# Rescheduling of layer 1's finishing steps within the row-pair loop

A Trainium2 kernel in raw Bass, reviewed for correctness before it was run.

## The reference

~~~python
import numpy as np
import jax
import jax.numpy as jnp
def _softmax(x, axis=-1):
    return jax.nn.softmax(x, axis=axis)
def _gelu(x):
    return jax.nn.gelu(x, approximate=True)
def _silu(x):
    return jax.nn.silu(x)
def _sigmoid(x):
    return jax.nn.sigmoid(x)
def _layernorm(x, axis=-1, eps=1e-05):
    m = jnp.mean(x, axis=axis, keepdims=True)
    v = jnp.var(x, axis=axis, keepdims=True)
    return (x - m) / jnp.sqrt(v + eps)
def _scatter_add(tgt, idx, src, axis=0):
    return tgt.at[idx].add(src)
def _segment_sum(src, seg, n):
    return jax.ops.segment_sum(src, seg, n)
kernel_name = 'mk_adj_resnorm_d2_adj_r2_402dfb'
def setup_inputs(seed: int=0):
    np.random.seed(seed)
    _w = jnp.asarray
    def _rec_inputs():
        import jax
        import jax.numpy as jnp
        _gk = jax.random.key(seed)
        x = -0.0005207 + 1.001 * jax.random.normal(jax.random.fold_in(_gk, 1), (8192, 128), jnp.float32)
        _a = jax.random.bernoulli(jax.random.fold_in(_gk, 2), 0.000976562, (8192, 8192))
        _a = jnp.logical_or(_a, jnp.swapaxes(_a, -1, -2))
        _a = jnp.logical_or(_a, jnp.eye(8192, dtype=bool))
        _af = _a.astype(jnp.float32)
        _af = _af * jax.random.uniform(jax.random.fold_in(_gk, 3), (8192, 8192), jnp.float32, 0.05, 1)
        adj = _af
        return (x, adj)
    x, adj = _rec_inputs()
    def _L0_gnn_setup():
        import jax, jax.numpy as jnp
        import numpy as np
        N = 8192
        F_IN = 128
        F_OUT = 128
        key = jax.random.key(seed)
        k1, k2, k3, k4 = jax.random.split(key, 4)
        x = jax.random.normal(k1, (N, F_IN), dtype=jnp.float32)
        adj = jax.random.uniform(k2, (N, N), dtype=jnp.float32)
        bound = 1.0 / np.sqrt(2 * F_IN)
        W = jax.random.uniform(k3, (F_OUT, 2 * F_IN), minval=-bound, maxval=bound, dtype=jnp.float32)
        b = jax.random.uniform(k4, (F_OUT,), minval=-bound, maxval=bound, dtype=jnp.float32)
        return {'x': x, 'adj': adj, 'W': W, 'b': b}
    _L0_gnn_all = _L0_gnn_setup()
    _L0_gnn_in = {k: v for k, v in _L0_gnn_all.items() if k in ('W', 'b')}
    del _L0_gnn_all
    def _L1_gnn_setup():
        import jax, jax.numpy as jnp
        import numpy as np
        N = 4096
        IN_DIM = 128
        OUT_DIM = 128
        EDGE_P = 0.002
        key = jax.random.key(seed)
        k1, k2, k3, k4 = jax.random.split(key, 4)
        H = jax.random.normal(k1, (N, IN_DIM), dtype=jnp.float32)
        A = (jax.random.uniform(k2, (N, N)) < EDGE_P).astype(jnp.float32)
        limit = np.sqrt(6.0 / (IN_DIM + OUT_DIM)).astype(np.float32)
        W = jax.random.uniform(k3, (OUT_DIM, IN_DIM), minval=-limit, maxval=limit, dtype=jnp.float32)
        bound = 1.0 / np.sqrt(IN_DIM)
        b = jax.random.uniform(k4, (OUT_DIM,), minval=-bound, maxval=bound, dtype=jnp.float32)
        return {'H': H, 'A': A, 'W': W, 'b': b}
    _L1_gnn_all = _L1_gnn_setup()
    _L1_gnn_in = {k: v for k, v in _L1_gnn_all.items() if k in ('W', 'b')}
    del _L1_gnn_all
    return {'x': x, 'adj': adj, 'L0_gnn_W': _L0_gnn_in['W'], 'L0_gnn_b': _L0_gnn_in['b'], 'L1_gnn_W': _L1_gnn_in['W'], 'L1_gnn_b': _L1_gnn_in['b']}
def reference(x, adj, L0_gnn_W, L0_gnn_b, L1_gnn_W, L1_gnn_b):
    import jax
    import jax.numpy as jnp
    def _L0_gnn_ref(x, adj, W, b):
        import jax, jax.numpy as jnp
        import numpy as np
        N = 8192
        F_IN = 128
        F_OUT = 128
        neigh = adj @ x
        W_self = W[:, :F_IN]
        W_neigh = W[:, F_IN:]
        return x @ W_self.T + neigh @ W_neigh.T + b
    def _L1_gnn_ref(H, A, W, b):
        import jax, jax.numpy as jnp
        import numpy as np
        N = 4096
        IN_DIM = 128
        OUT_DIM = 128
        EDGE_P = 0.002
        n = A.shape[0]
        A_t = A + jnp.eye(n, dtype=A.dtype)
        D = A_t.sum(axis=1)
        D_inv = jnp.where(D > 0, D ** (-0.5), jnp.zeros_like(D))
        A_norm = D_inv[:, None] * A_t * D_inv[None, :]
        HW = H @ W.T + b
        return jax.nn.relu(A_norm @ HW)
    x = _layernorm(x + _L0_gnn_ref(x, adj, L0_gnn_W, L0_gnn_b), axis=-1)
    x = _layernorm(x + _L1_gnn_ref(x, adj, L1_gnn_W, L1_gnn_b), axis=-1)
    return x
_drawn_inputs = setup_inputs
def setup_inputs(seed=0):
    import zlib
    import numpy as np
    out = dict(_drawn_inputs(seed))
    spreads = {}
    factors = {}
    for name, (base, spread) in spreads.items():
        noise = np.random.default_rng([zlib.crc32(name.encode()), seed]).standard_normal(out[name].shape)
        drawn = base * np.exp(spread * noise) if base else spread * noise
        out[name] = jnp.asarray(drawn.astype(out[name].dtype))
    for name, factor in factors.items():
        out[name] = (out[name] * factor).astype(out[name].dtype)
    return out
~~~

## The kernel before

This version passed the check below.

~~~python
import concourse.bass as bass
from concourse import mybir
from contextlib import ExitStack, nullcontext
P = 128
F = 128
MB = 512
KC = MB // P
SB = 4
RAW = 4
HALF = KC // 2
RING = 4
EPS = 1e-5
TINY = 1.2e-38
def two_layers(nc, tiles, x_t, w0_t, w1_t, b0, b1, eye, out):
    fp32, fp32r = mybir.dt.float32, mybir.dt.float32r
    ALU, ACT = mybir.AluOpType, mybir.ActivationFunctionType
    N = x_t.shape[1]
    NB = N // MB
    NS = NB // SB
    HALVES = 2 * NB
    XLOADS = RAW
    XCOLS = N // XLOADS
    LAST = F - 1
    ROWS1 = [(0, 0, 1), (0, 1, SB), (1, 0, 1), (1, 1, SB)] + [(s, 0, SB) for s in range(2, NS)]
    FIRST = HALVES // 2
    def row_tiles(s):
        return NB + SB * s
    def base1(s):
        return sum(SB * row_tiles(t) for t in range(s))
    def late_rows(s):
        return sum(SB * t for t in range(s))
    def row_halves(s):
        order = [(None, q) for q in range(FIRST)]
        order += [(u, q) for u in range(s) for q in range(2 * SB)]
        order += [(None, q) for q in range(FIRST, HALVES)]
        return [(k, u, q) for k, (u, q) in enumerate(order)]
    def column(q):
        return (q // 2 - SB) % NB
    def releases(s, r):
        return late_rows(s) + r * s + (SB * (s - 1) + r)
    PAIRS = [(0, 1), (1, NB // 2)]
    BASE2 = base1(NS)
    USUAL = dict(add=0, turn=1, low=3, fetch=4, norm=5, scale=7, g=8, round=9, split=10)
    EARLY = dict(add=0, turn=1, fetch=2, norm=2, low=3, g=4, scale=5, round=5, split=6)
    FINISH = dict(add=1, turn=3, relu=7, residual=7, scale=9)
    def pair_halves(first):
        order = [(0, q) for q in range(2 * SB)] + [(1, q) for q in range(2 * SB)]
        if first:
            order = order[:2 * SB - 2] + order[2 * SB:2 * SB + 2] + order[2 * SB - 2:2 * SB] + order[2 * SB + 2:]
        return [(k, row, q) for k, (row, q) in enumerate(order)]
    def finish_steps(first, k, pair):
        steps = []
        for name, after in FINISH.items():
            if first:
                if k == 2 * SB + 2 + after:
                    steps.append((name, 0))
            elif k % (2 * SB) == after % (2 * SB):
                steps.append((name, pair * 2 + k // (2 * SB) - 1 - after // (2 * SB)))
        return steps[::-1]
    LEFT0 = [name for name, after in FINISH.items() if 4 * SB <= 2 * SB + 2 + after and after < 2 * SB]
    LEFT_LAST = [name for name, after in FINISH.items() if after >= 2 * SB]
    def span(eng, lo, hi):
        return nullcontext(lo) if hi - lo == 1 else eng.Fori(lo, hi)
    x1_spill = nc.dram_tensor("x1_spill", (NB, P, KC * F), fp32, kind="Internal").ap()
    low_spill = nc.dram_tensor("low_spill", (NB, P, MB), fp32, kind="Internal").ap()
    out_v = out.rearrange("(i c p) f -> i p c f", c=KC, p=P)
    ctx = ExitStack()
    with ctx:
        def sb(name, shape, dt=fp32):
            return ctx.enter_context(nc.sbuf_tensor(name, shape, dt))
        def pb(name):
            return ctx.enter_context(nc.psum_tensor(name, [P, MB], fp32))
        def sem(name):
            return ctx.enter_context(nc.semaphore(name))
        z_hi = sb("z_hi", [P, NB, KC, F], fp32r)
        z_lo = sb("z_lo", [P, NB, KC, F], fp32r)
        g_hi = sb("g_hi", [P, NB, KC, F], fp32r)
        g_lo = sb("g_lo", [P, NB, KC, F], fp32r)
        raw = sb("raw", [P, RAW, KC * MB])
        a_hi = sb("a_hi", [P, RING, HALF, MB], fp32r)
        a_lo = sb("a_lo", [P, RING, HALF, MB], fp32r)
        acc_t = sb("acc_t", [P, MB])
        feat = sb("feat", [P, KC * F])
        x1 = sb("x1", [P, KC, F])
        h = sb("h", [P, KC, F])
        wide = sb("wide", [P, KC * F])
        low = sb("low", [P, MB])
        ws_t = sb("ws_t", [P, F])
        w1_sb = sb("w1_sb", [P, F])
        ident = sb("ident", [P, P])
        ident_r = sb("ident_r", [P, P], fp32r)
        averager = sb("averager", [P, P])
        not_last = sb("not_last", [P, 1])
        b1_bc = sb("b1_bc", [P, F])
        b0_col = sb("b0_col", [P, 1])
        b0_last = sb("b0_last", [P, 1])
        stats = sb("stats", [P, KC, 6])
        mean_var = sb("mean_var", [P, KC, 2])
        deg = sb("deg", [P, KC])
        deg_pos = sb("deg_pos", [P, KC])
        pow_in = sb("pow_in", [P, 2 * KC])
        pow_out = sb("pow_out", [P, 2 * KC])
        minus_half = sb("minus_half", [P, 2 * KC])
        dinv = sb("dinv", [P, NB * KC])
        wn_t = feat[:, 0:F]
        g_raw = wide[:, :].rearrange("p (c f) -> p c f", c=KC)
        x1_back = z_hi[:, :, :, :].bitcast(fp32)
        low_back = z_lo[:, :, :, :].bitcast(fp32).rearrange("p j c f -> p j (c f)")
        relu_v = feat[:, :].rearrange("p (c f) -> p c f", c=KC)
        acc0 = pb("acc0")
        acc1 = pb("acc1")
        acc2 = pb("acc2")
        ps_tr = pb("ps_tr")
        ps_hw = pb("ps_hw")
        ps_mean = pb("ps_mean")
        ps_late = [pb(f"ps_late{n}") for n in range(2)]
        ps_z = [*ps_late, ps_tr, ps_hw]
        tr_v = ps_tr[:, :].rearrange("p (c f) -> p c f", c=KC)
        hw_v = ps_hw[:, :].rearrange("p (c f) -> p c f", c=KC)
        s_const = sem("const_loaded")
        s_b0 = sem("b0_loaded")
        s_fill = sem("constants_filled")
        s_idr = sem("ident_r_ready")
        s_wnld = sem("wn_loaded")
        s_wn = sem("wn_shifted")
        s_w = sem("weights_shifted")
        s_raw = [sem(f"raw_loaded{n}") for n in range(RAW)]
        s_zp = sem("z_in_psum")
        s_zh = sem("z_hi_ready")
        s_z = sem("z_ready")
        s_hi = sem("a_hi_ready")
        s_lo = sem("a_lo_ready")
        s_used = sem("half_used")
        s_xt = sem("x_t_loaded")
        s_row = sem("layer0_row_done")
        s_ht = sem("h_t_ready")
        s_tr = sem("h_in_psum")
        s_h = sem("h_ready")
        s_stat = sem("stats_ready")
        s_rstd = sem("rstd_ready")
        s_dinv = sem("dinv_ready")
        s_x1 = sem("x1_ready")
        s_x1st = sem("x1_stored")
        s_hw = sem("hw_in_psum")
        s_gr = sem("g_raw_ready")
        s_gh = sem("g_hi_ready")
        s_g = sem("g_ready")
        s_lowown = sem("own_low_copied")
        s_lowsum = sem("late_low_summed")
        s_lateld = sem("late_low_loaded")
        s_latest = sem("late_low_stored")
        s_lowst = sem("low_stored")
        s_back = sem("x1_and_low_back")
        s_wmean = sem("w1_mean_in_psum")
        s_oa = sem("first_half_copied")
        s_ot = sem("acc_t_ready")
        s_relu = sem("relu_ready")
        s_y = sem("y_ready")
        s_x1free = sem("x1_free")
        s_lowfree = sem("low_free")
        s_yfree = sem("y_free")
        s_yst = sem("y_stored")
        s_dve = sem("dve_step")
        s_pool = sem("pool_step")
        s_apart = sem("wait_apart")
        block = ctx.enter_context(nc.Block())
        @block.sync
        def _(sp):
            def load_x(n):
                sp.dma_start(raw[:, n, 0:XCOLS], x_t[:, n * XCOLS:(n + 1) * XCOLS]).then_inc(s_raw[n], 16)
            sp.dma_start(wn_t, w0_t[F:2 * F, :]).then_inc(s_wnld, 16)
            load_x(0)
            sp.dma_start(ws_t[:, :], w0_t[0:F, :]).then_inc(s_const, 16)
            sp.dma_start(w1_sb[:, :], w1_t).then_inc(s_const, 16)
            sp.dma_start(ident[:, :], eye).then_inc(s_const, 16)
            sp.dma_start(b1_bc[:, :], b1.to_broadcast([P, F])).then_inc(s_const, 16)
            sp.dma_start(b0_col[:, :], b0).then_inc(s_const, 16)
            sp.dma_start(b0_last[:, :], b0[LAST:F, :].to_broadcast([P, 1])).then_inc(s_const, 16)
            for n in range(1, XLOADS):
                load_x(n)
            def load(used, n, tile):
                if not (isinstance(used, int) and used == 0):
                    sp.wait_ge(s_lo, 2 * used + 2 * (n - RAW) + 2)
                sp.dma_start(raw[:, n, :], tiles[bass.ds(tile, 1), :, :].rearrange("o p n -> p (o n)")
                             ).then_inc(s_raw[n], 16)
            for n in range(RAW):
                sp.wait_ge(s_zp, (n + 1) * (NB // XLOADS))
                load(0, n, n)
            with sp.Fori(1, SB * NB // RAW) as quad:
                for n in range(RAW):
                    load(quad * RAW, n, quad * RAW + n)
            for s in range(1, NS):
                with sp.Fori(0, SB) as r:
                    used = base1(s) + r * row_tiles(s)
                    row = SB * s + r
                    for k in range(0, row_tiles(s), RAW):
                        late = k // RAW - FIRST // 2 // RAW
                        if late < 0:
                            tile = row * NB + k
                        elif late < s:
                            tile = (SB * late + r) * NB + SB * s
                        else:
                            tile = row * NB + k - RAW * s
                        for n in range(RAW):
                            load(used + k, n, tile + n)
            for k, row, q in pair_halves(True)[::2]:
                used = BASE2 + k // 2
                load(used - used % RAW, used % RAW, row * NB + q // 2)
            with sp.Fori(2, NB) as row:
                for n in range(RAW):
                    load(BASE2 + SB * row, n, row * NB + n)
        @block.scalar
        def _(act):
            act.sem_inc(s_relu, 1)
            for j in range(NB):
                act.wait_ge(s_zp, j + 1)
                nc.scalar.activation(z_hi[:, j, :, 0:LAST],
                                     ps_z[j % len(ps_z)][:, :].rearrange("p (c f) -> p c f", c=KC)[:, :, 0:LAST],
                                     ACT.Copy).then_inc(s_zh, 1)
            act.wait_ge(s_const, 6 * 16)
            nc.scalar.activation(ident_r[:, :], ident[:, :], ACT.Copy).then_inc(s_idr, 1)
            def split(done, t, hh):
                if hh == 0:
                    act.wait_ge(s_raw[t % RAW], (16 // RAW) * done + 16 * (t // RAW + 2))
                q = 2 * done + 2 * t + hh
                if not (isinstance(q, int) and q < RING):
                    act.wait_ge(s_used, q - RING + 1)
                n = (2 * t + hh) % RING
                nc.scalar.activation(a_hi[:, n, :, :],
                                     raw[:, t % RAW, hh * HALF * MB:(hh + 1) * HALF * MB]
                                     .rearrange("p (c m) -> p c m", c=HALF), ACT.Copy).then_inc(s_hi, 1)
            def copy_first(used, row):
                act.wait_ge(s_used, used)
                if not (isinstance(row, int) and row == 0):
                    act.wait_ge(s_hw, row)
                nc.scalar.activation(acc_t[:, :], acc0[:, :], ACT.Identity, bias=b0_col[:, 0:1]
                                     ).then_inc(s_oa, 1)
            def fetch_h(row):
                act.wait_ge(s_tr, row + 1)
                nc.scalar.activation(deg[:, :], tr_v[:, :, LAST], ACT.Copy)
                nc.scalar.activation(h[:, :, 0:LAST], tr_v[:, :, 0:LAST], ACT.Copy).then_inc(s_h, 1)
            def round_g(row):
                act.wait_ge(s_gr, row + 1)
                nc.scalar.activation(g_hi[:, bass.ds(row, 1), :, :].rearrange("p o c f -> p (o c) f"),
                                     g_raw, ACT.Copy).then_inc(s_gh, 1)
            def layer0_steps(when, q, used, low_before, row):
                if q == when["low"] and low_before is not None:
                    act.wait_ge(s_used, used)
                    act.wait_ge(s_lowfree, low_before)
                    nc.scalar.activation(low[:, :], acc1[:, :], ACT.Copy).then_inc(s_lowown, 1)
                if q == when["fetch"]:
                    fetch_h(row)
                if q == when["round"]:
                    round_g(row)
            for s, lo, hi in ROWS1:
                with span(act, lo, hi) as r:
                    row = SB * s + r
                    used = base1(s) + r * row_tiles(s)
                    for k, u, q in row_halves(s):
                        split(used, k // 2, k % 2)
                        if u is None and s + lo > 0:
                            layer0_steps(USUAL, q, 2 * used,
                                         releases(s, r) if SB * s + lo > SB else None, row - 1)
                        if u is None and q == FIRST + 2:
                            copy_first(2 * used + FIRST, row)
            def relu(row):
                act.wait_ge(s_tr, NB + row + 1)
                act.wait_ge(s_stat, NB + row)
                for c in range(KC):
                    last = nc.scalar.activation(relu_v[:, c, :], tr_v[:, c, :], ACT.Relu,
                                                scale=dinv[:, bass.ds(row * KC + c, 1)])
                last.then_inc(s_relu, 1)
            for lo, hi in PAIRS:
                first = lo == 0
                with span(act, lo, hi) as pair:
                    for k, _, _ in pair_halves(first):
                        split(BASE2 + pair * 2 * SB, k // 2, k % 2)
                        if first:
                            layer0_steps(EARLY, k, 2 * BASE2, releases(NS, 0), NB - 1)
                        for name, row in finish_steps(first, k, pair):
                            if name == "relu":
                                relu(row)
                    if first and "relu" in LEFT0:
                        relu(0)
            relu(NB - 1)
        @block.vector
        def _(dve):
            dve.wait_ge(s_wnld, 16)
            nc.vector.tensor_scalar(wn_t[:, 0:LAST], wn_t[:, 0:LAST], wn_t[:, LAST:F], None, ALU.subtract
                                    ).then_inc(s_wn, 1)
            nc.vector.memset(z_hi[:, :, :, LAST:F].bitcast(fp32), 1.0)
            nc.vector.memset(z_lo[:, :, :, LAST:F].bitcast(fp32), 0.0)
            nc.vector.memset(h[:, :, LAST:F], 0.0)
            nc.vector.memset(averager[:, :], 1.0 / F)
            nc.vector.memset(minus_half[:, :], -0.5).then_inc(s_fill, 1)
            for j in range(NB):
                dve.wait_ge(s_zh, j + 1)
                nc.vector.tensor_tensor(z_lo[:, j, :, 0:LAST],
                                        ps_z[j % len(ps_z)][:, :].rearrange("p (c f) -> p c f", c=KC)[:, :, 0:LAST],
                                        z_hi[:, j, :, 0:LAST].bitcast(fp32), ALU.subtract).then_inc(s_z, 1)
            dve.wait_ge(s_const, 6 * 16)
            nc.vector.tensor_scalar(ws_t[:, 0:LAST], ws_t[:, 0:LAST], ws_t[:, LAST:F], None, ALU.subtract)
            nc.vector.tensor_scalar(not_last[:, :], ident[:, LAST:P], -1.0, 1.0, ALU.mult, ALU.add)
            nc.vector.tensor_scalar(b0_col[:, :], b0_col[:, :], b0_last[:, 0:1], None, ALU.subtract
                                    ).then_inc(s_dve, 1)
            dve.wait_ge(s_dve, 1)
            nc.vector.tensor_tensor(b0_col[:, :], b0_col[:, :], ident[:, LAST:P], ALU.add)
            nc.vector.memset(ws_t[:, LAST:F], 0.0).then_inc(s_dve, 1)
            dve.wait_ge(s_dve, 2)
            nc.vector.tensor_tensor(ws_t[:, 0:LAST], ws_t[:, 0:LAST], ident[:, 0:LAST], ALU.add
                                    ).then_inc(s_dve, 1)
            dve.wait_ge(s_dve, 3)
            nc.vector.tensor_scalar(ws_t[:, 0:LAST], ws_t[:, 0:LAST], ident[:, LAST:P], None, ALU.subtract)
            dve.wait_ge(s_wmean, 1)
            nc.vector.tensor_tensor(w1_sb[:, :], w1_sb[:, :], ps_mean[:, 0:F], ALU.subtract).then_inc(s_dve, 1)
            dve.wait_ge(s_dve, 4)
            nc.vector.tensor_scalar(w1_sb[:, :], w1_sb[:, :], not_last[:, 0:1], None, ALU.mult
                                    ).then_inc(s_w, 1)
            def split(done, t, hh):
                dve.wait_ge(s_hi, 2 * done + 2 * t + hh + 1)
                n = (2 * t + hh) % RING
                nc.vector.tensor_tensor(a_lo[:, n, :, :],
                                        raw[:, t % RAW, hh * HALF * MB:(hh + 1) * HALF * MB]
                                        .rearrange("p (c m) -> p c m", c=HALF),
                                        a_hi[:, n, :, :].bitcast(fp32), ALU.subtract).then_inc(s_lo, 1)
            START = 4
            def statistics(filled, count, step):
                dve.wait_ge(filled, count)
                for c in range(KC):
                    last = nc.vector.bn_stats(stats[:, c, :], h[:, c, :])
                last.then_inc(s_dve, 1)
                dve.wait_ge(s_dve, step)
                dve.sem_inc(s_apart, 1)
                for c in range(KC):
                    last = nc.vector.bn_aggr(mean_var[:, c, :], stats[:, c, :])
                last.then_inc(s_stat, 1)
            def normalise(dst, signal, count):
                dve.wait_ge(s_rstd, count)
                for c in range(KC):
                    last = nc.vector.tensor_scalar(dst[:, c, :], h[:, c, :], mean_var[:, c, 0:1],
                                                   pow_out[:, c:c + 1], ALU.subtract, ALU.mult)
                last.then_inc(signal, 1)
            def add_second(row):
                dve.wait_ge(s_row, row + 1)
                dve.wait_ge(s_oa, row + 1)
                nc.vector.tensor_tensor(acc_t[:, :], acc2[:, :], acc_t[:, :], ALU.add).then_inc(s_ht, 1)
            def norm_out(row):
                dve.wait_ge(s_x1free, row + 1)
                normalise(x1, s_x1, row + 1)
            def make_g(row):
                dve.wait_ge(s_hw, row + 1)
                dve.wait_ge(s_rstd, row + 1)
                for c in range(KC):
                    last = nc.vector.scalar_tensor_tensor(g_raw[:, c, :], hw_v[:, c, :], pow_out[:, c:c + 1],
                                                          b1_bc[:, :], ALU.mult, ALU.add)
                last.then_inc(s_dve, 1)
                dve.wait_ge(s_dve, 2 * row + START + 2)
                dve.wait_ge(s_dinv, row + 2)
                nc.vector.tensor_tensor(g_raw, g_raw,
                                        dinv[:, bass.ds(row * KC, KC)].unsqueeze(2).to_broadcast([P, KC, F]),
                                        ALU.mult).then_inc(s_gr, 1)
            def split_g(row):
                dve.wait_ge(s_gh, row + 1)
                nc.vector.tensor_tensor(
                    g_lo[:, bass.ds(row, 1), :, :].rearrange("p o c f -> p (o c) f"), g_raw,
                    g_hi[:, bass.ds(row, 1), :, :].rearrange("p o c f -> p (o c) f").bitcast(fp32),
                    ALU.subtract).then_inc(s_g, 1)
            def layer0_steps(when, q, row):
                if q == when["add"]:
                    add_second(row)
                if q == when["norm"]:
                    statistics(s_h, row + 1, 2 * row + START + 1)
                if q == when["scale"]:
                    norm_out(row)
                if q == when["g"]:
                    make_g(row)
                if q == when["split"]:
                    split_g(row)
            def sum_late(s, r, u, end):
                late = late_rows(s) + r * s + u
                dve.wait_ge(s_used, end)
                if s == 1:
                    dve.wait_ge(s_lowfree, releases(s, r) + 1)
                    nc.vector.tensor_copy(low[:, :], ps_late[u % 2][:, :]).then_inc(s_lowsum, 1)
                else:
                    dve.wait_ge(s_lateld, 16 * (late - SB + 1))
                    nc.vector.tensor_tensor(low[:, :], ps_late[u % 2][:, :], low[:, :], ALU.add
                                            ).then_inc(s_lowsum, 1)
            for s, lo, hi in ROWS1:
                with span(dve, lo, hi) as r:
                    row = SB * s + r
                    used = base1(s) + r * row_tiles(s)
                    for k, u, q in row_halves(s):
                        split(used, k // 2, k % 2)
                        if u is None and s + lo > 0:
                            layer0_steps(USUAL, q, row - 1)
                        if u is not None and u > 0 and q == 2:
                            sum_late(s, r, u - 1, 2 * used + FIRST + 2 * SB * u)
                        if s > 0 and u is None and q == FIRST + 2:
                            sum_late(s, r, s - 1, 2 * used + FIRST + 2 * SB * s)
            START2 = START + 2 * NB
            def add_low(bank, used, row):
                dve.wait_ge(s_used, used)
                dve.wait_ge(s_tr, NB + row)
                before = low[:, :].unsqueeze(1)
                if not (isinstance(row, int) and row == NB - 1):
                    before = low_back[:, bass.ds(row, 1), :]
                nc.vector.tensor_tensor(acc_t[:, :].unsqueeze(1), bank[:, :].unsqueeze(1), before, ALU.add
                                        ).then_inc(s_ot, 1)
            def residual(row):
                dve.wait_ge(s_relu, row + 2)
                from_x1 = x1[:, :, :]
                if not (isinstance(row, int) and row == NB - 1):
                    from_x1 = x1_back[:, bass.ds(row, 1), :, :].rearrange("p o c f -> p (o c) f")
                nc.vector.tensor_tensor(h[:, :, :], relu_v, from_x1, ALU.add).then_inc(s_dve, 1)
                statistics(s_dve, 2 * row + START2 + 1, 2 * row + START2 + 2)
            def finish(row):
                dve.wait_ge(s_yfree, row + 1)
                normalise(g_raw, s_y, NB + row + 1)
            for lo, hi in PAIRS:
                first = lo == 0
                with span(dve, lo, hi) as pair:
                    base = 2 * BASE2 + pair * 4 * SB
                    for k, _, _ in pair_halves(first):
                        split(BASE2 + pair * 2 * SB, k // 2, k % 2)
                        if first:
                            layer0_steps(EARLY, k, NB - 1)
                        for name, row in finish_steps(first, k, pair):
                            if name == "add":
                                if first:
                                    dve.wait_ge(s_back, 2 * 16 * (NB - 1))
                                bank = acc0 if first or k >= 2 * SB else acc1
                                add_low(bank, base + k - FINISH["add"], row)
                            if name == "residual":
                                residual(row)
                            if name == "scale":
                                finish(row)
                    if first and "residual" in LEFT0:
                        residual(0)
                    if first and "scale" in LEFT0:
                        finish(0)
            if "scale" in LEFT_LAST:
                finish(NB - 2)
            dve.wait_ge(s_lowown, NB - SB)
            add_low(acc1, 2 * BASE2 + 2 * SB * NB, NB - 1)
            residual(NB - 1)
            finish(NB - 1)
        @block.gpsimd
        def _(pool):
            for free in (s_dinv, s_x1free, s_lowfree, s_yfree):
                pool.sem_inc(free, 1)
            pool.wait_ge(s_fill, 1)
            def row_of(t, row):
                return t[bass.ds(row, 1), :, :].rearrange("o p n -> p (o n)")
            def powers1(row):
                pool.wait_ge(s_stat, row + 1)
                pool.sem_inc(s_apart, 1)
                nc.gpsimd.tensor_scalar(pow_in[:, 0:KC], mean_var[:, :, 1], EPS, None, ALU.add)
                nc.gpsimd.tensor_scalar(deg_pos[:, :], deg[:, :], 0.0, None, ALU.is_gt)
                nc.gpsimd.tensor_scalar(pow_in[:, KC:2 * KC], deg[:, :], TINY, None, ALU.max
                                        ).then_inc(s_pool, 1)
                pool.wait_ge(s_pool, row + 1)
                nc.gpsimd.tensor_tensor(pow_out[:, :], pow_in[:, :], minus_half[:, :], ALU.pow
                                        ).then_inc(s_rstd, 1)
                pool.wait_ge(s_rstd, row + 1)
                nc.gpsimd.tensor_tensor(dinv[:, bass.ds(row * KC, KC)], pow_out[:, KC:2 * KC], deg_pos[:, :],
                                        ALU.mult).then_inc(s_dinv, 1)
            def powers2(row):
                pool.wait_ge(s_stat, NB + row + 1)
                pool.sem_inc(s_apart, 1)
                nc.gpsimd.tensor_scalar(pow_in[:, 0:KC], mean_var[:, :, 1], EPS, None, ALU.add
                                        ).then_inc(s_pool, 1)
                pool.wait_ge(s_pool, NB + row + 1)
                nc.gpsimd.tensor_tensor(pow_out[:, 0:KC], pow_in[:, 0:KC], minus_half[:, 0:KC], ALU.pow
                                        ).then_inc(s_rstd, 1)
            def landed(stored, free, n):
                pool.wait_ge(stored, 16 * (n + 1))
                pool.sem_inc(free, 1)
            def store_x1(row):
                pool.wait_ge(s_x1, row + 1)
                pool.sem_inc(s_apart, 1)
                pool.dma_start(row_of(x1_spill, row), x1[:, :, :].rearrange("p c f -> p (c f)")
                               ).then_inc(s_x1st, 16)
            def load_xt(row):
                pool.wait_ge(s_g, row)
                pool.sem_inc(s_apart, 1)
                pool.dma_start(wide[:, :], x_t[:, bass.ds(row * MB, MB)]).then_inc(s_xt, 16)
            def store_own(row):
                pool.wait_ge(s_lowown, row - SB + 1)
                pool.sem_inc(s_apart, 1)
                pool.dma_start(row_of(low_spill, row), low[:, :]).then_inc(s_lowst, 16)
                landed(s_lowst, s_lowfree, row - SB)
            def late(s, r, u):
                n = late_rows(s) + r * s + u
                if s > 1:
                    pool.dma_start(low[:, :], row_of(low_spill, SB * u + r)).then_inc(s_lateld, 16)
                pool.wait_ge(s_lowsum, n + 1)
                pool.sem_inc(s_apart, 1)
                pool.dma_start(row_of(low_spill, SB * u + r), low[:, :]).then_inc(s_latest, 16)
                landed(s_latest, s_lowfree, n)
            def bring_back(columns, used):
                for n, j in enumerate(columns):
                    if j == NB - 1:
                        continue
                    pool.wait_ge(s_used, used + 2 * n + 2)
                    pool.dma_start(x1_back[:, j, :, :].rearrange("p c f -> p (c f)"), x1_spill[j, :, :]
                                   ).then_inc(s_back, 16)
                    pool.dma_start(low_back[:, j, :], low_spill[j, :, :]).then_inc(s_back, 16)
            for s, lo, hi in ROWS1[:-1] + [(NS - 1, 0, SB - 1), (NS - 1, SB - 1, SB)]:
                with span(pool, lo, hi) as r:
                    row = SB * s + r
                    bringing = lo == SB - 1 and s == NS - 1
                    used = 2 * base1(NS - 1) + 2 * (SB - 1) * row_tiles(NS - 1)
                    if s + lo > 0:
                        powers1(row - 1)
                        store_x1(row - 1)
                    if s * SB + lo > SB:
                        store_own(row - 1)
                    if s + lo > 0:
                        landed(s_x1st, s_x1free, row - 1)
                    load_xt(row)
                    if bringing:
                        bring_back([column(q) for q in range(0, 2 * SB, 2)], used)
                    for u in range(s):
                        late(s, r, u)
                    if bringing:
                        bring_back([column(q) for q in range(2 * SB, FIRST, 2)], used + 2 * SB)
                        bring_back([column(q) for q in range(FIRST, HALVES, 2)],
                                   used + FIRST + 2 * SB * (NS - 1))
            powers1(NB - 1)
            def store_y(row):
                pool.wait_ge(s_y, row + 1)
                pool.sem_inc(s_apart, 1)
                pool.dma_start(out_v[bass.ds(row, 1), :, :, :].rearrange("o p c f -> p (o c) f"), g_raw
                               ).then_inc(s_yst, 16)
            with pool.Fori(0, NB - 1) as row:
                powers2(row)
                store_y(row)
                landed(s_yst, s_yfree, row)
            powers2(NB - 1)
            store_y(NB - 1)
            landed(s_yst, s_yfree, NB - 1)
        @block.tensor
        def _(pe):
            pe.wait_ge(s_wn, 1)
            for j in range(NB):
                n = j // (NB // XLOADS)
                if j % (NB // XLOADS) == 0:
                    pe.wait_ge(s_raw[n], 16)
                if j >= len(ps_z):
                    pe.wait_ge(s_z, j - len(ps_z) + 1)
                for c in range(KC):
                    k0 = (j * KC + c) * P - n * XCOLS
                    last = nc.tensor.matmul(ps_z[j % len(ps_z)][:, c * F:(c + 1) * F], raw[:, n, k0:k0 + P], wn_t,
                                            start=True, stop=True)
                last.then_inc(s_zp, 1)
            pe.wait_ge(s_const, 6 * 16)
            pe.wait_ge(s_fill, 1)
            nc.tensor.matmul(ps_mean[:, 0:F], averager[:, :], w1_sb[:, :], start=True, stop=True
                             ).then_inc(s_wmean, 1)
            def high(acc, n, w, first):
                for c in range(HALF):
                    for k, part in enumerate((w[1], w[0])):
                        nc.tensor.matmul(acc[:, :], part[:, c, :], a_hi[:, n, c, :],
                                         start=first and c + k == 0, stop=False)
            def low_part(acc, n, w, final):
                for c in range(HALF):
                    last = nc.tensor.matmul(acc[:, :], w[0][:, c, :], a_lo[:, n, c, :], start=False,
                                            stop=final and c == HALF - 1)
                return last
            def chunks(hi, lo, j, hh):
                return [t[:, j, hh * HALF:(hh + 1) * HALF, :] for t in (hi, lo)]
            def add_x(row):
                pe.wait_ge(s_w, 1)
                pe.wait_ge(s_xt, 16 * (row + 1))
                nc.tensor.matmul(acc2[:, :], ws_t[:, :], wide[:, :], start=False, stop=True
                                 ).then_inc(s_row, 1)
            def transpose_h(row):
                pe.wait_ge(s_ht, row + 1)
                pe.wait_ge(s_dinv, row + 1)
                for c in range(KC):
                    last = nc.tensor.transpose(ps_tr[:, c * P:(c + 1) * P], acc_t[:, c * P:(c + 1) * P],
                                               ident[:, :])
                last.then_inc(s_tr, 1)
            def project_h(row):
                for c in range(KC):
                    last = nc.tensor.matmul(ps_hw[:, c * F:(c + 1) * F], acc_t[:, c * P:(c + 1) * P],
                                            w1_sb[:, :], start=True, stop=True)
                last.then_inc(s_hw, 1)
            def layer0_steps(when, q, row):
                if q == when["turn"]:
                    transpose_h(row)
                    project_h(row)
            for s, lo, hi in ROWS1:
                with span(pe, lo, hi) as r:
                    row = SB * s + r
                    used = 2 * base1(s) + 2 * row_tiles(s) * r
                    if s + lo == 0:
                        pe.wait_ge(s_z, NB)
                    for k, u, q in row_halves(s):
                        n = k % RING
                        if u is not None:
                            bank = ps_late[u % 2]
                            g = chunks(g_hi, g_lo, SB * (s - 1) + q // 2, q % 2)
                            if u == 0 and q == 0:
                                pe.wait_ge(s_g, SB * s)
                            if q == 0 and SB * s + lo > SB:
                                pe.wait_ge(s_lowsum, late_rows(s) + r * s + max(u - 1, 0))
                            pe.wait_ge(s_hi, used + k + 1)
                            high(bank, n, g, q == 0)
                            pe.wait_ge(s_lo, used + k + 1)
                            low_part(bank, n, g, q == 2 * SB - 1).then_inc(s_used, 1)
                            continue
                        j = column(q)
                        bank = acc0 if q < FIRST else acc2
                        final = q == HALVES - 1
                        if q == 0 and s + lo > 0:
                            pe.wait_ge(s_oa, row)
                        if q == FIRST and s + lo > 0:
                            pe.wait_ge(s_ht, row)
                        z = chunks(z_hi, z_lo, j, q % 2)
                        pe.wait_ge(s_hi, used + k + 1)
                        high(bank, n, z, q % FIRST == 0)
                        pe.wait_ge(s_lo, used + k + 1)
                        last = low_part(bank, n, z, q == FIRST - 1)
                        if j < SB * s:
                            if final:
                                add_x(row)
                            g = chunks(g_hi, g_lo, j, q % 2)
                            if j == 0 and q % 2 == 0:
                                pe.wait_ge(s_g, SB * s - 1)
                                pe.wait_ge(s_lowown, row - SB)
                            if j == SB * s - 1 and q % 2 == 0:
                                pe.wait_ge(s_g, SB * s)
                            high(acc1, n, g, j == 0 and q % 2 == 0)
                            last = low_part(acc1, n, g, j == SB * s - 1 and q % 2 == 1)
                        last.then_inc(s_used, 1)
                        if final and j >= SB * s:
                            add_x(row)
                        if s + lo > 0:
                            layer0_steps(USUAL, q, row - 1)
            def transpose_ag(row):
                pe.wait_ge(s_ot, row + 1)
                pe.wait_ge(s_relu, row + 1)
                for c in range(KC):
                    ps = ps_tr[:, c * P:(c + 1) * P]
                    nc.tensor.matmul(ps, acc_t[:, c * P:(c + 1) * P], ident[:, :], start=True, stop=False)
                    for g in (g_lo, g_hi):
                        last = nc.tensor.matmul(ps, ident_r[:, :],
                                                g[:, bass.ds(row, 1), c, :].rearrange("p o f -> p (o f)"),
                                                start=False, stop=g is g_hi)
                last.then_inc(s_tr, 1)
            for lo, hi in PAIRS:
                first = lo == 0
                with span(pe, lo, hi) as pair:
                    for k, second, q in pair_halves(first):
                        row = pair * 2 + second
                        bank = acc1 if second else acc0
                        half = 2 * BASE2 + pair * 4 * SB + k
                        if q == 0 and not first:
                            pe.wait_ge(s_ot, row - 1)
                        elif q == 0 and second:
                            pe.wait_ge(s_lowown, NB - SB)
                        elif q == 0:
                            pe.wait_ge(s_oa, NB)
                        if first and not second and q == 2 * SB - 2:
                            pe.wait_ge(s_g, NB)
                        g = chunks(g_hi, g_lo, NB - SB + q // 2, q % 2)
                        pe.wait_ge(s_hi, half + 1)
                        high(bank, k % RING, g, q == 0)
                        pe.wait_ge(s_lo, half + 1)
                        low_part(bank, k % RING, g, q == 2 * SB - 1).then_inc(s_used, 1)
                        if first:
                            layer0_steps(EARLY, k, NB - 1)
                        for name, row in finish_steps(first, k, pair):
                            if name == "turn":
                                transpose_ag(row)
            transpose_ag(NB - 1)
def kernel(x, adj, L0_gnn_W, L0_gnn_b, L1_gnn_W, L1_gnn_b):
    import numpy as np
    import concourse.bacc as bacc
    from concourse.bass_utils import run_bass_kernel_spmd
    x, adj, w0, w1, b0, b1 = (np.asarray(a) for a in (x, adj, L0_gnn_W, L1_gnn_W, L0_gnn_b, L1_gnn_b))
    n, nb = x.shape[0], x.shape[0] // MB
    tiles = adj.reshape(nb, MB, nb, KC, P).transpose(0, 2, 4, 3, 1)
    tiles = np.roll(tiles, SB, axis=1)
    arrays = {
        "tiles": np.ascontiguousarray(tiles).reshape(nb * nb, P, KC * MB),
        "x_t": np.ascontiguousarray(x.T),
        "w0_t": np.ascontiguousarray(w0.T),
        "w1_t": np.ascontiguousarray(w1.T),
        "b0": np.ascontiguousarray(b0.reshape(F, 1)),
        "b1": np.ascontiguousarray(b1.reshape(1, F)),
        "eye": np.eye(P, dtype=np.float32),
    }
    nc = bacc.Bacc("TRN2", target_bir_lowering=False, num_devices=1)
    fp32 = mybir.dt.float32
    args = [nc.dram_tensor(name, a.shape, fp32, kind="ExternalInput").ap() for name, a in arrays.items()]
    out = nc.dram_tensor("out", (n, F), fp32, kind="ExternalOutput").ap()
    two_layers(nc, *args, out)
    result = run_bass_kernel_spmd(nc, [arrays], core_ids=[0])
    return result.results[0]["out"]
~~~

## The change

The finishing work of each layer-1 row (adding the low part, the turn in PSUM, ReLU, the residual with its statistics, and the final scaling) is placed later against the halves of the following rows. ReLU, residual and scale are also given separate slots. The extra distance lets each engine reach a step after its operands are ready, so the tensor engine's stream of halves is held up less. The arithmetic and the semaphores are unchanged; only the offsets in `FINISH`, from which the Scalar, Vector and Tensor programs take these steps, move.

~~~diff
--- before.py
+++ after.py
@@ -41,9 +41,9 @@
     PAIRS = [(0, 1), (1, NB // 2)]
     BASE2 = base1(NS)
     USUAL = dict(add=0, turn=1, low=3, fetch=4, norm=5, scale=7, g=8, round=9, split=10)
     EARLY = dict(add=0, turn=1, fetch=2, norm=2, low=3, g=4, scale=5, round=5, split=6)
-    FINISH = dict(add=1, turn=3, relu=7, residual=7, scale=9)
+    FINISH = dict(add=2, turn=4, relu=8, residual=9, scale=11)
     def pair_halves(first):
         order = [(0, q) for q in range(2 * SB)] + [(1, q) for q in range(2 * SB)]
         if first:
             order = order[:2 * SB - 2] + order[2 * SB:2 * SB + 2] + order[2 * SB - 2:2 * SB] + order[2 * SB + 2:]
~~~

## The check

The check is the build for the chip, then a run in the instruction-level simulator with its race detector on. The run must end, and the outputs must be finite and agree with the reference within bounds. The ways it can end:

A. it passes
B. a data race: two accesses to the same memory (SBUF, PSUM or DRAM) that nothing orders, a PSUM bank conflict among them
C. a semaphore race: a wait that different increments can meet, or an increment or clear that is not ordered with a wait and can change what the wait sees
D. deadlock or hang: instructions wait on each other for ever, whether the build finds the cycle, the simulator stops, or the run times out
E. NaN or inf turns up in an output or on the way
F. wrong values: finite, but they differ from the reference by more than the check allows
G. a read of memory that was never written or still holds another tile's data, or an access out of bounds
H. the build refuses the kernel: no space, an operand or instruction that the hardware rules do not allow, or a check of the builder such as low-precision accumulation
I. the chip stops the program with an error

## The review, before the run

With N = 8192: NB = 16, SB = 4 and 2·SB = 8. The loop runs pair 0 alone, then pairs 1 to 7.

**Where the steps land.** In pair 0, `k == 2 * SB + 2 + after` puts add(0) at k=12 and turn(0) at k=14. ReLU, residual and scale would fall at 18, 19 and 21, past the last k of 15. `LEFT0` needs `after < 2 * SB` and `after` of at least 6, so it is now empty. Pair 1 picks these steps up with `after // (2 * SB)` = 1: relu(0) at k=0, residual(0) at k=1, scale(0) at k=3. The start of the pipeline loses nothing.

**Steady state.** Each group of eight halves runs relu(r) at slot 0, residual(r) at 1, add(r+1) at 2, scale(r) at 3 and turn(r+1) at 4.
- `acc0`/`acc1`: the add waits for `base + k - FINISH["add"]`. That is base+10 in pair 0, where row 0 ends after ten halves, and base+0 or base+8 later. All are correct. The matmuls that reuse the bank wait on `s_ot`, `row - 1`.
- `acc_t`: add(r+1) now precedes scale(r), but scale does not touch `acc_t`. The add waits `s_tr >= NB + row`, so transpose_ag(r) has read it.
- `ps_tr`: transpose_ag(r+1) waits `s_relu >= r + 2`, so relu(r) has read it.
- `feat`: relu(r) waits `s_stat >= NB + r`, so residual(r-1) has read it.
- `h`, `mean_var`, `pow_out`: residual(r) still follows finish(r-1) in the Vector program, and its wait on `s_relu` covers finish(r-1)'s reads. The Pool step waits for the new statistics.
- `g_raw`: finish waits `s_yfree`, as before.
- `s_dve`: residual and statistics keep their order, so `2 * row + START2 + 1` and `+ 2` still match.
- Indices: `pair * 2 - 2` runs from 0, so the `dinv` and `x1_back` slices stay in bounds.
- Ring of four: no step waits on a half that its own engine has yet to supply.

No new race shows up in the loop.

**The end of the pipeline.** This deserves the least trust. In pair 7, relu and residual at k=0/1 serve row 12 and at k=8/9 row 13. Scale serves the same rows at k=3 and k=11. The adds and turns reach rows 13 and 14. Row 14 = NB-2 therefore leaves the loop still needing relu, residual and scale, and `LEFT_LAST` now holds all three names.

The tails do not consume all of them. Scalar emits only `relu(NB - 1)` after its loop. Vector tests only `if "scale" in LEFT_LAST:` and calls `finish(NB - 2)`. With the old offsets relu and residual of row 14 came at k=15 of the last pair, so no tail was needed. Now relu(14) and residual(14) are emitted nowhere.

**Counts at the tail.**
- `s_stat`: 16 from layer 0 plus residuals 0 to 13 gives 30.
- Pool, row 14 of `pool.Fori(0, NB - 1)`: `powers2` waits `s_stat >= NB + 14 + 1` = 31, for ever.
- Vector, `finish(NB - 2)`: `s_yfree >= 15` is met once row 13 is stored. `normalise` then waits `s_rstd >= 31`; `s_rstd` stands at 30, and only the blocked `powers2(14)` raises it.
- Vector never reaches `add_low(acc1, ..., NB - 1)`, so `s_ot` stops at 15.
- Tensor, `transpose_ag(NB - 1)`: waits `s_ot >= 16` and `s_relu >= 16`. `s_relu` stops at 15, one initial increment plus relu 0 to 13.
- Scalar, `relu(NB - 1)`: waits `s_tr >= 32` while `s_tr` stops at 31, and `s_stat >= 31` while it stops at 30.

All four engines block with no increment left to come. The waits sit before the instructions that would use missing data, so no wrong value or unordered access precedes the stall. The build has no evident reason to refuse changed offsets.

Chances: A 1%, B 2%, C 1%, D 93%, E 0%, F 1%, G 1%, H 1%, I 0%.

Forecast: D.

## The result

The version deadlocked.

~~~text
DeadlockException: Deadlock detected!
simulate(): machine quiescent with 9 timeline(s) still parked — deadlock:
  core 0 I-2408: parked on SemWait { wait: SyncWait { sync_type: semaphore, id: 120, ant_name: Some("h_in_psum"), wait_mode: sem_ge_imm, wait_value: Some(32), wait_reg: None }, receive_overhead_ns: 4 }
  core 0 I-3915: parked on SemWait { wait: SyncWait { sync_type: semaphore, id: 123, ant_name: Some("rstd_ready"), wait_mode: sem_ge_imm, wait_value: Some(31), wait_reg: None }, receive_overhead_ns: 7 }
  core 0 I-3916: parked on DeviceAcquire { device: Engine { engine: DVE, component: WAIT_STAGE }, role: OTHER, parts: DeviceParts { mask: 65535, mode: 0 } }
  core 0 I-3917: parked on DeviceAcquire { device: Engine { engine: DVE, component: WAIT_STAGE }, role: OTHER, parts: DeviceParts { mask: 65535, mode: 0 } }
  core 0 I-3918: parked on DeviceAcquire { device: Engine { engine: DVE, component: WAIT_STAGE }, role: OTHER, parts: DeviceParts { mask: 65535, mode: 0 } }
  core 0 I-3921: parked on DeviceAcquire { device: Engine { engine: DVE, component: WAIT_STAGE }, role: OTHER, parts: DeviceParts { mask: 65535, mode: 0 } }
  core 0 I-4364: parked on SemWait { wait: SyncWait { sync_type: semaphore, id: 122, ant_name: Some("stats_ready"), wait_mode: sem_ge_reg, wait_value: None, wait_reg: Some("Pool_tmp_4361") }, receive_overhead_ns: 8 }
  core 0 I-7751: parked on SemWait { wait: SyncWait { sync_type: semaphore, id: 139, ant_name: Some("acc_t_ready"), wait_mode: sem_ge_imm, wait_value: Some(16), wait_reg: None }, receive_overhead_ns: 12 }
  core 0 I-7776: parked on SemWait { wait: SyncWait { sync_type: semaphore, id: 97, ant_name: Some("barrier_Pool_Activation_PE_DVE_SP_release"), wait_mode: sem_ge_imm, wait_value: Some(1), wait_reg: None }, receive_overhead_ns: 0 }
  Core 0: DVE waits for PL, PL waits for DVE.
  The program has branches, so an instruction said to be still to come may never run.
  Core 0: DVE is stuck at I-3915 (TensorScalarPtr, kernel.py:340): rstd_ready (Sem123) is 30 and must be >= 31. PL I-4367 (TensorTensor, kernel.py:474) adds 1 on each pass of its loop, and PL is stuck in that loop at I-4364; 1 more instruction would add to it.
  Core 0: PL is stuck at I-4364 (EventSemaphore, just before kernel.py:471): stats_ready (Sem122) is 30 and must be >= 31. DVE I-3935 (BNStatsAggregate, kernel.py:335) would add 1, but comes 15 instructions after I-3915, where DVE is stuck.
[cut]
~~~

## The repair

A later version passed the same check. Against the failing version:

~~~diff
--- before.py
+++ after.py
@@ -42,7 +42,7 @@
     BASE2 = base1(NS)
     USUAL = dict(add=0, turn=1, low=3, fetch=4, norm=5, scale=7, g=8, round=9, split=10)
     EARLY = dict(add=0, turn=1, fetch=2, norm=2, low=3, g=4, scale=5, round=5, split=6)
-    FINISH = dict(add=2, turn=4, relu=8, residual=9, scale=11)
+    FINISH = dict(add=0, turn=3, relu=7, residual=7, scale=9)
     def pair_halves(first):
         order = [(0, q) for q in range(2 * SB)] + [(1, q) for q in range(2 * SB)]
         if first:
~~~

## Why

**The fault.** `FINISH = dict(add=2, turn=4, relu=8, residual=9, scale=11)` moves `relu` and `residual` to `2 * SB` = 8 or beyond. The code after the loop runs neither of them for the row that this leaves over.

**Which row falls out.** With N = 8192, NB is 16 and the last pair is 7. `finish_steps` assigns row `pair * 2 + k // (2 * SB) - 1 - after // (2 * SB)`. For `after` below 8, a step in pair 7 serves rows 13 and 14. For `after` from 8 to 15 the last term is 1, so it serves rows 12 and 13.

`add` and `turn` stay below 8 and reach row 14. `relu`, `residual` and `scale` stop at row 13. The start loses nothing, because pair 1 picks up row 0 once `LEFT0` is empty.

`LEFT_LAST` now holds `relu`, `residual` and `scale`. The Vector program consults it only in `if "scale" in LEFT_LAST:`, which runs `finish(NB - 2)`. The Scalar program goes straight to `relu(NB - 1)`. So relu and residual of row 14 exist nowhere in the program.

**Counts at the stop.**
- `s_stat`: 16 from layer 0 and 14 from residuals 0 to 13 give 30.
- `s_rstd`: 16 plus 14 also give 30.
- `s_relu`: the initial 1 and relu 0 to 13 give 15.
- `s_tr`: 16 plus turns 0 to 14 give 31.
- `s_ot`: 15.

**The message, in code order.**
- Vector, after its loop, is in `finish(NB - 2)`. `normalise` waits for `rstd_ready` >= NB + 14 + 1 = 31.
- Pool, in `pool.Fori(0, NB - 1)` at row 14, stands at the first line of `powers2`. It waits for `stats_ready` >= 31, before the `s_rstd` increment that Vector needs.
- Later in Vector's code comes `residual(NB - 1)`, the only remaining increment of `s_stat`. This is the `BNStatsAggregate` that the tool places 15 instructions after the stuck one.
- Tensor waits in `transpose_ag(NB - 1)` for `acc_t_ready` >= 16. The increment is in Vector's `add_low` for row 15, after its stuck point.
- Scalar waits in `relu(NB - 1)` for `h_in_psum` >= 32. That increment follows Tensor's stuck point.

The printed cycle, "DVE waits for PL, PL waits for DVE", is how the omission shows itself. Reordering Vector's tail would not cure it. `residual(NB - 1)` waits for `s_relu` >= 17, and with relu(14) missing the program's increments of it add up to only 16.

**The repair.** `relu=7` and `residual=7` remove the fault. Both fall below 8 again, so pair 7 emits them for row 14 at k = 15, and `LEFT0` again supplies row 0. Every missing increment returns, so for these offsets it is a cure.

`scale=9` does not bear on the deadlock. Both 9 and 11 give the same rows, and the tail covers row 14 either way. `add=0` and `turn=3` do not bear on it either, since those steps reached row 14 in the failing version too.

The trap in the tail code remains: any later `relu` or `residual` offset of 8 or more drops row 14 again. Keeping the late slots would need `relu(NB - 2)` before `relu(NB - 1)` in the Scalar program, and `residual(NB - 2)` before `finish(NB - 2)` in the Vector program, each under its `LEFT_LAST` test (not run).

**Not settled.** No run shows whether the failing version's `add=2` and `turn=4` would pass with the old later offsets, or whether any of these offsets runs faster. The tool output is cut, and the printed part does not name the engine parked on the barrier semaphore.

## On a chip

A chip would hang as well, whatever the timing. Row 14's increment of `s_stat` is absent from the program, and the one that remains, in `residual(NB - 1)`, stands behind Vector's wait for `s_rstd` >= 31. The increment of `s_rstd` that Vector needs stands in turn behind Pool's wait for `s_stat` >= 31. This rests on the code. The Trainium skill's page "Debugging Trainium Hangs" lists unsatisfiable semaphore waits among the causes of a kernel-level hang.

## The review in hindsight

The review named the cause and the letter. The deciding step was to follow the steps out of the last trip. It computed that row 14 "leaves the loop still needing relu, residual and scale". It then set `LEFT_LAST` against the code that uses it: "The tails do not consume all of them."

Its counts agree with the tool: `s_stat` and `s_rstd` at 30 against 31, Tensor waiting for `s_ot` of 16, and Scalar waiting for `s_tr` of 32.

One line holds only within the loop. It says of `s_dve` that "`2 * row + START2 + 1` and `+ 2` still match". At row 15 they would not. START2 is 36, so residual 15 expects 67, while 14 earlier rows at two increments each and its own would give 65. The line stands under the steady-state heading, and Vector blocks earlier, so the forecast is unaffected.

## What to carry to other kernels

When a software-pipelined loop takes its steps from a table of offsets, recompute for every changed offset which rows the first and last trips serve. In this kernel an offset that crosses the length of a row, `2 * SB` = 8 halves (half a trip), shifts the step by a whole row. Then check that the code before and after the loop emits every step left over, on every engine, and not only the one that used to be left over. Total each semaphore's increments over all rows and compare them with the last wait: one missing row appears as a count short by what that row would have added (here one on `s_stat`, two on `s_dve`), and the tool may print it as a cycle between two engines.
